# Own staging rows for the single-unit expert blocks, and an earlier index cast in the expert-output scatter

A Trainium2 kernel in raw Bass, reviewed for correctness before it was run.

## The reference

~~~python
import numpy as np
import jax
import jax.numpy as jnp
def _softmax(x, axis=-1):
    return jax.nn.softmax(x, axis=axis)
def _gelu(x):
    return jax.nn.gelu(x, approximate=True)
def _silu(x):
    return jax.nn.silu(x)
def _sigmoid(x):
    return jax.nn.sigmoid(x)
def _layernorm(x, axis=-1, eps=1e-05):
    m = jnp.mean(x, axis=axis, keepdims=True)
    v = jnp.var(x, axis=axis, keepdims=True)
    return (x - m) / jnp.sqrt(v + eps)
def _scatter_add(tgt, idx, src, axis=0):
    return tgt.at[idx].add(src)
def _segment_sum(src, seg, n):
    return jax.ops.segment_sum(src, seg, n)
kernel_name = 'mk_recurrent_d1_jaxref_r8_073b31'
def setup_inputs(seed: int=0):
    np.random.seed(seed)
    _w = jnp.asarray
    def _L0_attn_setup():
        import jax, jax.numpy as jnp
        import numpy as np
        D_MODEL = 256
        NHEAD = 16
        LN_EPS = 1e-05
        key = jax.random.key(seed)
        ks = jax.random.split(key, 6)
        scale = 1.0 / np.sqrt(D_MODEL)
        return {'x': jax.random.normal(ks[0], (4, 512, D_MODEL), dtype=jnp.float32), 'Wq': jax.random.normal(ks[1], (D_MODEL, D_MODEL), dtype=jnp.float32) * scale, 'Wv': jax.random.normal(ks[2], (D_MODEL, D_MODEL), dtype=jnp.float32) * scale, 'Wg': jax.random.normal(ks[3], (D_MODEL, D_MODEL), dtype=jnp.float32) * scale, 'Wo': jax.random.normal(ks[4], (D_MODEL, D_MODEL), dtype=jnp.float32) * scale, 'beta': jnp.full((NHEAD,), -0.2, dtype=jnp.float32), 'ln_g': jnp.ones((D_MODEL,), dtype=jnp.float32), 'ln_b': jnp.zeros((D_MODEL,), dtype=jnp.float32)}
    _L0_attn_in = _L0_attn_setup()
    def _L0_ffn_setup():
        import jax, jax.numpy as jnp
        import numpy as np
        NUM_EXPERTS = 8
        TOP_K = 2
        key = jax.random.key(seed)
        ks = jax.random.split(key, 5)
        B, L, D, H = (2, 256, 256, 512)
        return {'layer_input': jax.random.normal(ks[0], (B, L, D), jnp.float32), 'router_weight': jax.random.normal(ks[1], (NUM_EXPERTS, D), jnp.float32) * 0.02, 'w_in': jax.random.normal(ks[2], (NUM_EXPERTS, 2 * H, D), jnp.float32) * 0.02, 'w_out': jax.random.normal(ks[3], (NUM_EXPERTS, D, H), jnp.float32) * 0.02, 'bias': jax.random.normal(ks[4], (D,), jnp.float32) * 0.02}
    _L0_ffn_in = _L0_ffn_setup()
    _d = {'L0_attn_x': _L0_attn_in['x'], 'L0_attn_Wq': _L0_attn_in['Wq'], 'L0_attn_Wv': _L0_attn_in['Wv'], 'L0_attn_Wg': _L0_attn_in['Wg'], 'L0_attn_Wo': _L0_attn_in['Wo'], 'L0_attn_beta': _L0_attn_in['beta'], 'L0_attn_ln_g': _L0_attn_in['ln_g'], 'L0_attn_ln_b': _L0_attn_in['ln_b'], 'L0_ffn_router_weight': _L0_ffn_in['router_weight'], 'L0_ffn_w_in': _L0_ffn_in['w_in'], 'L0_ffn_w_out': _L0_ffn_in['w_out'], 'L0_ffn_bias': _L0_ffn_in['bias']}
    _x0 = _d['L0_attn_x']
    _d['L0_attn_x'] = jax.random.normal(jax.random.fold_in(jax.random.key(seed), 1), (8, 512, 256), dtype=_x0.dtype)
    del _x0
    return _d
def reference(L0_attn_x, L0_attn_Wq, L0_attn_Wv, L0_attn_Wg, L0_attn_Wo, L0_attn_beta, L0_attn_ln_g, L0_attn_ln_b, L0_ffn_router_weight, L0_ffn_w_in, L0_ffn_w_out, L0_ffn_bias):
    def _L0_attn_ref(x, Wq, Wv, Wg, Wo, beta, ln_g, ln_b):
        import jax, jax.numpy as jnp
        import numpy as np
        D_MODEL = 256
        NHEAD = 16
        LN_EPS = 1e-05
        B, S, D = x.shape
        H = NHEAD
        Dh = D // H
        q = (x @ Wq).reshape(B, S, H, Dh)
        v = (x @ Wv).reshape(B, S, H, Dh)
        lam = jax.nn.sigmoid(beta)[None, :, None]
        v_t = jnp.moveaxis(v, 1, 0)
        def step(prev, vt):
            new = lam * prev + vt
            return (new, new)
        _, rest = jax.lax.scan(step, v_t[0], v_t[1:])
        states = jnp.concatenate([v_t[:1], rest], axis=0)
        states = jnp.moveaxis(states, 0, 1)
        y = (q * states).reshape(B, S, D)
        mu = jnp.mean(y, axis=-1, keepdims=True)
        var = jnp.var(y, axis=-1, keepdims=True)
        y = (y - mu) * jax.lax.rsqrt(var + LN_EPS) * ln_g + ln_b
        gate = jax.nn.silu(x @ Wg)
        y = y * gate
        return y @ Wo
    def _L0_ffn_ref(layer_input, router_weight, w_in, w_out, bias):
        import jax, jax.numpy as jnp
        import numpy as np
        NUM_EXPERTS = 8
        TOP_K = 2
        B, L, D = layer_input.shape
        x = layer_input.reshape(-1, D)
        T = x.shape[0]
        logits = (x @ router_weight.T).astype(jnp.float32)
        top_vals, top_idx = jax.lax.top_k(logits, TOP_K)
        top_gates = jax.nn.softmax(top_vals, axis=1).astype(x.dtype)
        dense_gates = jnp.zeros((T, NUM_EXPERTS), x.dtype)
        dense_gates = dense_gates.at[jnp.arange(T)[:, None], top_idx].set(top_gates)
        def expert_step(acc, ew):
            wi, wo, g = ew
            h = x @ wi.T
            a, b = jnp.split(h, 2, axis=-1)
            o = jax.nn.silu(a) * b @ wo.T
            return (acc + g[:, None] * o, None)
        acc, _ = jax.lax.scan(expert_step, jnp.zeros_like(x), (w_in, w_out, dense_gates.T))
        return acc.reshape(B, L, D) + bias
    x = L0_attn_x
    xn = _layernorm(x, axis=-1)
    s = _L0_attn_ref(xn, L0_attn_Wq, L0_attn_Wv, L0_attn_Wg, L0_attn_Wo, L0_attn_beta, L0_attn_ln_g, L0_attn_ln_b)
    g = _silu(_L0_ffn_ref(xn, L0_ffn_router_weight, L0_ffn_w_in, L0_ffn_w_out, L0_ffn_bias))
    x = x + s * g
    return x
_drawn_inputs = setup_inputs
def setup_inputs(seed=0):
    import zlib
    import numpy as np
    out = dict(_drawn_inputs(seed))
    spreads = {'L0_attn_beta': (-0.20000000298023224, 0.6),
     'L0_attn_ln_g': (1.0, 0.6),
     'L0_attn_ln_b': (0.0, 0.8)}
    factors = {'L0_attn_Wq': 6.976,
     'L0_attn_Wv': 6.883,
     'L0_attn_Wg': 7.312,
     'L0_attn_Wo': 6.877,
     'L0_ffn_router_weight': 8.0,
     'L0_ffn_w_in': 8.0,
     'L0_ffn_w_out': 8.0,
     'L0_ffn_bias': 37.82}
    for name, (base, spread) in spreads.items():
        noise = np.random.default_rng([zlib.crc32(name.encode()), seed]).standard_normal(out[name].shape)
        drawn = base * np.exp(spread * noise) if base else spread * noise
        out[name] = jnp.asarray(drawn.astype(out[name].dtype))
    for name, factor in factors.items():
        out[name] = (out[name] * factor).astype(out[name].dtype)
    return out
~~~

## The kernel before

This version passed the check below.

Parts that the change does not touch are left out, as marked.

~~~python
from contextlib import ExitStack
import numpy as np
import concourse.bass as bass
from concourse import mybir
F32, F16, I32 = mybir.dt.float32, mybir.dt.float16, mybir.dt.int32
ALU, ACT, AX = mybir.AluOpType, mybir.ActivationFunctionType, mybir.AxisListType
P = 128
B, S, D = 8, 512, 256
T = B * S
NT = T // P
KD = D // P
TPC = S // P
CH = B
NH = 16
E, HID, TOPK = 8, 512, 2
KH = HID // P
BLOCK = 256
SB = BLOCK // P
PAIRS = TOPK * T // BLOCK
SINGLES = E - 1
BLOCKS = PAIRS + SINGLES
LATE_PAIRS = 4
FIRST_ONE = PAIRS - LATE_PAIRS
PAST_ONES = FIRST_ONE + SINGLES
UNIT_ROWS = P
LIST = PAIRS + E
REGION = T + BLOCK
SLOTS = E * REGION + BLOCK
META = 4
ROW = D + META
EW = KD * 2 * HID + KH * D
W_CHUNKS = CH - 2
PIECES = 4
PIECE = E * EW // (W_CHUNKS * PIECES)
STAGES = 4
X_EARLY = 7
AHEAD = 4
GROUPS = 2
GT = NT // GROUPS
GC = CH // GROUPS
WSCALE = 16.0
EPS = 1e-5
MASKED = -3.0e38
ROWS_OUT = T + P
N_SCATTERS = TOPK * NT
SCATTERS_FIRST = 14
SCATTERS_IN = (9, 9, 8, 8, 8, 8, 0, 0)
POOL_ADDS = (1, 3, 5)
# ... lines 49 to 53 left out
def is_one(b):
    return isinstance(b, int) and FIRST_ONE <= b < PAST_ONES
def units(b):
    return 1 if is_one(b) else SB
def pair_no(b):
    return b - SINGLES if isinstance(b, int) and b >= PAST_ONES else b
def listed(b):
    return PAIRS + b - FIRST_ONE if is_one(b) else pair_no(b)
def pair_two_back(b):
    if isinstance(b, int) and b in (PAST_ONES, PAST_ONES + 1):
        return FIRST_ONE - 1 - (FIRST_ONE - 1 - b) % 2
    return b - 2
def metas_upto(b, i):
    if not isinstance(b, int):
        return (b * 8 + 16) if i == 0 else (b * 8 + 8)
    return 16 * sum(not is_one(a) for a in range(i, b + 1, 2))
def units_before(b, i):
    if not isinstance(b, int):
        return b if i == 0 else b - 1
    return sum(units(a) for a in range(i, b, 2))
def units_upto(b, i):
    if not isinstance(b, int):
        return b + 2 if i == 0 else b + 1
    return sum(units(a) for a in range(i, b + 1, 2))
def scatters_other(b, i):
    if not isinstance(b, int):
        return b if i == 0 else b + 1
    return sum(units(a) for a in range(1 - i, b, 2))
def build(nc, x, wq, wv, wg, wo, beta, ln_g, ln_b, router, w_exp, bias, out):
    ctx = ExitStack()
    with ctx:
        def sb(name, shape, dt=F32):
            return ctx.enter_context(nc.sbuf_tensor(name, shape, dt))
        def sem(name):
            return ctx.enter_context(nc.semaphore(name))
        slots_dram = nc.dram_tensor("slots_dram", (SLOTS, ROW), F32).ap()
        y_dram = nc.dram_tensor("y_dram", (ROWS_OUT, D), F32).ap()
        w_raw = sb("w_raw", [P, E * EW])
        w_hi = w_raw[:, 0:E * EW // 2].bitcast(F16)
        w_lo = w_raw[:, E * EW // 2:E * EW].bitcast(F16)
        xst = w_raw[:, E * EW - NT * D:E * EW].rearrange("p (t d) -> p t d", d=D)
        rows_raw = sb("rows_raw", [P, NT * ROW])
        rows = rows_raw[:, :].rearrange("p (t r) -> p t r", r=ROW)
        xs_raw = sb("xs_raw", [P, NT * D])
        xnT = xs_raw[:, :].bitcast(F16).rearrange("p (c q n) -> p c q n", c=CH, q=2 * KD)
        s_all = xs_raw[:, :].rearrange("p (t d) -> p t d", d=D)
        WORK = 5 * KD * S + STAGES * PIECE
        work = sb("work", [P, WORK])
        at = [0]
        def part(raw, words):
            at[0] += words
            return raw[:, at[0] - words:at[0]]
        def recurrence_buffers(raw):
            n = KD * S
            return (part(raw, n).rearrange("p (m n) -> p m n", m=KD),
                    part(raw, n).rearrange("p (m n) -> p m n", m=KD),
                    part(raw, n // 2).bitcast(F16).rearrange("p (m n) -> p m n", m=KD),
                    part(raw, n // 2).bitcast(F16).rearrange("p (m n) -> p m n", m=KD))
        z = part(work, KD * S).rearrange("p (j d) -> p j d", d=D)
        gate = part(work, KD * S).rearrange("p (m n) -> p m n", m=KD)
        x_early = work[:, at[0]:WORK].rearrange("p (t d) -> p t d", d=D)
        early_buffers = recurrence_buffers(work)
        wst = part(work, STAGES * PIECE).rearrange("p (s n) -> p s n", s=STAGES)
        assert at[0] == WORK and X_EARLY * TPC * D == WORK - 2 * KD * S
        wat_st = work[:, 0:4 * KD * D].rearrange("p (a k d) -> p a k d", a=4, k=KD)
        at[0] = 0
        slot_in = [part(rows_raw, SB * D).rearrange("p (s d) -> p s d", d=D) for _ in range(2)]
        split16 = [part(rows_raw, SB * D).bitcast(F16).rearrange("p (s h d) -> p s h d", s=SB, h=2)
                   for _ in range(2)]
        meta_in = [part(rows_raw, SB * META).rearrange("p (s r) -> p s r", r=META) for _ in range(2)]
        xT = [part(rows_raw, KD * BLOCK).bitcast(F16).rearrange("p (q n) -> p q n", q=2 * KD)
              for _ in range(2)]
        sil = [part(rows_raw, 2 * BLOCK).rearrange("p (m n) -> p m n", m=2) for _ in range(2)]
        g32 = [part(rows_raw, 2 * BLOCK).rearrange("p (m n) -> p m n", m=2) for _ in range(2)]
        g_hi = [part(rows_raw, KH * BLOCK // 2).bitcast(F16).rearrange("p (m n) -> p m n", m=KH)
                for _ in range(2)]
        g_lo = [part(rows_raw, KH * BLOCK // 2).bitcast(F16).rearrange("p (m n) -> p m n", m=KH)
                for _ in range(2)]
        ys = [part(rows_raw, SB * D).rearrange("p (s d) -> p s d", d=D) for _ in range(2)]
        is_first, gate_c, dest_f = [[part(rows_raw, SB) for _ in range(2)] for _ in range(3)]
        dest = [part(rows_raw, SB).bitcast(I32) for _ in range(2)]
        one_in = part(rows_raw, SINGLES * META).rearrange("p (n r) -> p n r", r=META)
        one_first, one_gate = [part(rows_raw, SINGLES) for _ in range(2)]
        one_dest = part(rows_raw, SINGLES).bitcast(I32)
        behind_cast = part(rows_raw, 2)
        assert at[0] <= NT * ROW
        at[0] = 0
        res = [part(w_raw, TPC * D).rearrange("p (t d) -> p t d", t=TPC) for _ in range(CH)]
        x_late = part(w_raw, (CH - X_EARLY) * TPC * D).rearrange("p (t d) -> p t d", d=D)
        assert at[0] <= E * EW
        def x_of(c):
            return (x_early[:, c * TPC:(c + 1) * TPC, :] if c < X_EARLY else
                    x_late[:, (c - X_EARLY) * TPC:(c - X_EARLY + 1) * TPC, :])
        at[0] = (E - 3) * EW // 2
        def routing(shape, dims, dt=F32, words=None):
            a = part(w_raw, (words or int(np.prod(shape))))
            a = a.bitcast(dt) if dt is not F32 else a
            return a.rearrange(f"p ({' '.join(dims)}) -> p {' '.join(dims)}", **dict(zip(dims, shape)))
        by_tile, by_expert = ((NT, E), "te"), ((GROUPS, E, GT), "get")
        e_of, lg, lg2, cand = [routing(*by_tile) for _ in range(4)]
        oh = [routing(*by_tile) for _ in range(TOPK)]
        run, slot_of = [routing(*by_expert) for _ in range(2)]
        seg = routing((E, GT), "et")
        chosen = routing(*by_expert, dt=F16, words=E * NT // 2)
# ... lines 158 to 180 left out
        neg_half = sb("neg_half", [P, TPC])
        spare = sb("spare", [P, 7])
        bn = [sb(f"bn{i}", [P, TPC, 6]) for i in range(AHEAD)]
        mv = [sb(f"mv{i}", [P, TPC, 2]) for i in range(AHEAD)]
# ... lines 185 to 190 left out
        bankA, bankB, bankC, bankD = [
            ctx.enter_context(nc.psum_tensor(f"bank{n}", [P, 2, 512], F32)) for n in "ABCD"]
        AB = [bankA, bankB]
# ... lines 194 to 231 left out
        one_h_ps, one_sil, one_g, one_gt_ps, one_g_hi, one_split = map(
            sem, ("one_h_ps", "one_sil", "one_g", "one_gt_ps", "one_g_hi", "one_split"))
        meta_ready, one_meta_loaded, one_meta_ready, dest_ready = map(
            sem, ("meta_ready", "one_meta_loaded", "one_meta_ready", "dest_ready"))
        y_scattered = [sem(f"y_scattered{i}") for i in range(2)]
        y_loaded = [sem(f"y_loaded{c}") for c in range(CH)]
        moe_silu, gated, dve_added, pool_added = map(sem, ("moe_silu", "gated", "dve_added", "pool_added"))
# ... lines 239 to 246 left out
        def _(sp):
            def load_x(g):
                for i in range(2):
                    if not isinstance(g, int) or g >= 2:
                        sp.wait_ge(x_loaded[i], g * 8)
                    sp.dma_start(xst[:, bass.ds(g * TPC + i * TPC, TPC), :],
                                 x_v[:, bass.ds(g * TPC + i * TPC, TPC), :]).then_inc(x_loaded[i], 16)
            repeat(sp, 2, CH, 2, load_x)
            def load_w(c):
                for i in range(PIECES):
                    if not isinstance(c, int) or c * PIECES + i >= STAGES:
                        sp.wait_ge(w_lo_ready, c * PIECES + (i + 1 - STAGES))
                    sp.dma_start(wst[:, i % STAGES, :], w_exp_v[:, bass.ds(c * PIECES + i, 1), :].rearrange(
# ... lines 260 to 282 left out
            def load_meta(b, i):
                if not isinstance(b, int) or b >= 2:
                    sp.wait_ge(meta_ready, pair_no(pair_two_back(b)) + 1)
                row = sp.value_load(blk_row[0:1, bass.ds(listed(b), 1)], min_val=0, max_val=E * REGION // P)
                sp.dma_start(meta_in[i], slots_v[:, bass.ds(row, SB), D:ROW]).then_inc(meta_loaded[i], 16)
            def transpose_slots(b, i):
                sp.wait_ge(slot_lo_ready, b + 1)
                if not isinstance(b, int):
                    sp.wait_ge(h_ps, b * 2 - 2)
                elif is_one(b - 2):
                    sp.wait_ge(one_h_ps, b - 1 - FIRST_ONE)
                elif b >= 2:
                    sp.wait_ge(h_ps, pair_no(b - 2) * 2 + 2)
                if not isinstance(b, int) or 2 <= b < BLOCKS - 2:
                    load_slots(b + 2, i)
                for s in range(units(b)):
# ... lines 299 to 309 left out
            def next_slots(b, i):
                transpose_slots(b, i)
                if not isinstance(b, int) or b >= 3 and not is_one(b - 1):
                    load_meta(b - 1, 1 - i)
            def two(b):
                next_slots(b, 0)
                next_slots(b + 1, 1)
                for c in range(b - 2, min(b, X_EARLY)) if isinstance(b, int) and b >= 2 else ():
                    if c == 0:
                        sp.wait_ge(w_lo_ready, W_CHUNKS * PIECES)
                        sp.wait_ge(o_ps, CH)
                    tiles = slice(c * TPC, (c + 1) * TPC)
                    sp.dma_start(x_early[:, tiles, :].rearrange("p t d -> p (t d)"), x_again[:, c, :])\
                      .then_inc(x_early_loaded, 16)
                for n in range(b - 2, min(b, SINGLES)) if isinstance(b, int) else ():
                    row = sp.value_load(blk_row[0:1, PAIRS + n:PAIRS + n + 1], min_val=0,
                                        max_val=E * REGION // P)
                    sp.dma_start(one_in[:, n:n + 1, :], slots_v[:, bass.ds(row, 1), D:ROW])\
                      .then_inc(one_meta_loaded, 16)
            for b in range(2, X_EARLY + 3, 2):
                two(b)
            with sp.Fori(X_EARLY + 3, FIRST_ONE - 3, 2) as b:
                two(b)
            for b in range(FIRST_ONE - 2, BLOCKS):
                next_slots(b, b % 2)
            load_meta(BLOCKS - 1, (BLOCKS - 1) % 2)
            sp.wait_ge(y_ps, BLOCKS)
            sp.dma_start(flat(x_late), x_again[:, X_EARLY, :]).then_inc(x_late_loaded, 16)
            for i in range(2):
                sp.wait_ge(y_scattered[i], 16 * units_before(BLOCKS, i))
            for c in range(CH):
                sp.dma_start(flat(res[c]), y_v[:, c, :]).then_inc(y_loaded[c], 16)
# ... lines 342 to 350 left out
        def _(pool):
# ... lines 352 to 360 left out
            pool.memset(neg_half[:, :], -0.5)
            pool.memset(spare[:, :], 0.0)
            pool.memset(ident32[:, :], 0.0)
            pool.memset(not_before[:, :], -1.0)
# ... lines 365 to 370 left out
            def rstd(i, var_ready, count, out_ready):
                pool.wait_ge(var_ready, count)
                if out_ready is x_rstd:
                    pool.tensor_scalar(stat[i][:, 2, :], mv[i][:, :, 0], -1.0, None, ALU.mult)
                    step(pool.tensor_scalar(stat[i][:, 0, :], mv[i][:, :, 1], EPS, None, ALU.add))
                step(pool.tensor_tensor(stat[i][:, 1, :], stat[i][:, 0, :], neg_half[:, :], ALU.pow))
                pool.tensor_tensor(stat[i][:, 2, :], stat[i][:, 2, :], stat[i][:, 1, :],
# ... lines 378 to 384 left out
            for a, pairs, odds in ((pair_of, (0, [[1, PAIRS]]), (PAIRS, [[1, E // 2], [0, 2]])),
                                   (odd_of, (SINGLES, [[1, PAIRS]]), (0, [[1, E]])),
                                   (unit_of, (0, [[SB, PAIRS]]), (SB * PAIRS, [[1, E]]))):
                for part_of, (first, pattern) in ((a[:, 0:PAIRS], pairs), (a[:, PAIRS:LIST], odds)):
                    pool.iota(part_of, pattern, base=first, channel_multiplier=0,
                              allow_small_or_imprecise_dtypes=True)
            step(pool.memset(n_pair[:, E:E + 1], 0.0))
# ... lines 392 to 400 left out
            scatters = [(pos_i[k][:, t:t + 1], rows[:, t, :]) for t in range(NT) for k in range(TOPK)]
            def scatter(first, end):
                for a in range(first, end):
                    slot, row = scatters[a]
                    if a % (TOPK * GT) == 0:
                        pool.wait_ge(routed, a // (TOPK * GT) + 1)
                    pool.indirect_dma_start(
                        out=slots_dram, out_offset=bass.IndirectOffsetOnAxis(slot, 0),
                        in_=row, in_offset=None,
                        bounds_check=SLOTS - 1, oob_is_err=False).then_inc(rows_scattered, 16)
            done = SCATTERS_FIRST
            scatter(0, done)
            for c in range(CH):
                if c >= 1:
                    pool.wait_ge(z_ready, c)
                rstd(0, y_var, c + 1, y_rstd)
                end = done + SCATTERS_IN[c]
                scatter(done, end)
                done = end
            n_meta = n[0]
            def meta(b, i, first):
                pool.wait_ge(meta_loaded[i], metas_upto(b, i))
                if not first:
                    pool.wait_ge(y_sb, pair_two_back(b) + 1)
                steps = n_meta + (b - SINGLES + 1 if isinstance(b, int) and b >= PAST_ONES else b) * 3
                e_b = blk_e[:, bass.ds(listed(b), 1)].to_broadcast([P, SB])
                pool.tensor_tensor(is_first[i][:, :], meta_in[i][:, :, 0], e_b, ALU.subtract)\
                    .then_inc(pool_step, 1)
                pool.wait_ge(pool_step, steps + 1)
                pool.tensor_tensor(spare[:, i:i + 1], spare[:, 6:7], spare[:, 6:7], ALU.add)
                pool.tensor_scalar(is_first[i][:, :], is_first[i][:, :], 0.0, None, ALU.is_equal)\
                    .then_inc(pool_step, 1)
                pool.wait_ge(pool_step, steps + 2)
                pool.tensor_tensor(gate_c[i][:, :], meta_in[i][:, :, 1], is_first[i][:, :], ALU.mult)\
                    .then_inc(pool_step, 1)
                pool.wait_ge(pool_step, steps + 3)
                pool.tensor_tensor(gate_c[i][:, :], gate_c[i][:, :], meta_in[i][:, :, 2], ALU.add)
                pool.tensor_copy(dest_f[i][:, :], meta_in[i][:, :, 3]).then_inc(meta_ready, 1)
            def meta_ones():
                pool.wait_ge(one_meta_loaded, 16 * SINGLES)
                before = n_meta + 3 * FIRST_ONE
                pool.tensor_tensor(one_first, one_in[:, :, 0], blk_e[:, PAIRS:BLOCKS], ALU.subtract)\
                    .then_inc(pool_step, 1)
                pool.wait_ge(pool_step, before + 1)
                pool.tensor_scalar(one_first, one_first, 0.0, None, ALU.is_equal).then_inc(pool_step, 1)
                pool.wait_ge(pool_step, before + 2)
                pool.tensor_tensor(one_gate, one_in[:, :, 1], one_first, ALU.mult).then_inc(pool_step, 1)
                pool.wait_ge(pool_step, before + 3)
                pool.tensor_tensor(one_gate, one_gate, one_in[:, :, 2], ALU.add)
                pool.tensor_copy(one_dest, one_in[:, :, 3]).then_inc(one_meta_ready, 1)
            def scatter_y(b, i, first=False):
                ones = is_one(b)
                pool.wait_ge(y_sb, b + 1)
                if first:
                    pool.wait_ge(y_started, 16 * (NT // (2 * TPC) + 1))
                else:
                    pool.wait_ge(y_scattered[1 - i], 16 * scatters_other(b, i))
                if not ones:
                    pool.wait_ge(meta_ready, pair_no(b) + 1)
                    if not isinstance(b, int) or b >= 2:
                        pool.wait_ge(y_scattered[i], 16 * units_before(b, i))
                    pool.tensor_tensor(spare[:, 2 + i:3 + i], spare[:, 6:7], spare[:, 6:7], ALU.add)
                    pool.tensor_copy(dest[i][:, :], dest_f[i][:, :]).then_inc(dest_ready, 1)
                    pool.wait_ge(dest_ready, pair_no(b) + 1)
                    pool.tensor_tensor(behind_cast[:, i:i + 1], spare[:, 6:7], spare[:, 6:7], ALU.add)
                for s in range(units(b)):
                    to = one_dest[:, b - FIRST_ONE:b - FIRST_ONE + 1] if ones else dest[i][:, s:s + 1]
                    pool.indirect_dma_start(
                        out=y_dram, out_offset=bass.IndirectOffsetOnAxis(to, 0),
                        in_=ys[i][:, (b - FIRST_ONE) // 2 % 2 if ones else s, :], in_offset=None,
                        bounds_check=ROWS_OUT - 1,
                        oob_is_err=True, compute_op=ALU.add).then_inc(y_scattered[i], 16)
            pool.wait_ge(rows_scattered, 16 * N_SCATTERS)
            meta(0, 0, True)
            meta(1, 1, True)
            scatter_y(0, 0, True)
            with pool.Fori(2, FIRST_ONE - 1, 2) as b:
                meta(b, 0, False)
                scatter_y(b - 1, 1)
                meta(b + 1, 1, False)
                scatter_y(b, 0)
            meta_ones()
            scatter_y(FIRST_ONE - 1, 1)
            pool.wait_ge(one_meta_ready, 1)
            for b in range(FIRST_ONE, BLOCKS):
                scatter_y(b, b % 2)
                if PAST_ONES <= b + 2 < BLOCKS:
                    meta(b + 2, b % 2, False)
            for c in POOL_ADDS:
                pool.wait_ge(x_early_loaded, 16 * X_EARLY)
                pool.wait_ge(gated, c + 1)
                pool.tensor_tensor(flat(res[c]), flat(res[c]), flat(x_of(c)), ALU.add).then_inc(pool_added, 1)
        @block.scalar
        def _(act):
            act.dma_start(rt_st[:, :, :], router).then_inc(rt_loaded, 16)
            for n, a in enumerate((wq, wv, wg, wo)):
                act.dma_start(wat_st[:, n, :, :], a.rearrange("(k p) d -> p k d", p=P))\
                   .then_inc(wat_loaded, 16)
            for n, a in enumerate((beta, ln_g, ln_b)):
                act.dma_start(cols[:, n, :], a).then_inc(cols_loaded, 16)
            act.wait_ge(consts, 2)
            act.activation(spare[:, 3:4], spare[:, 2:3], ACT.Silu)
            act.wait_ge(rt_loaded, 16)
            act.activation(rt[:, :, 0, :], rt_st[:, :, :], ACT.Copy, scale=WSCALE).then_inc(rt_hi, 1)
            def norm_x(g):
                i = g % AHEAD
                act.wait_ge(x_rstd, g + 1)
                for j in range(g * TPC, (g + 1) * TPC):
                    last = act.activation(rows[:, j, 0:D], xst[:, j, :], ACT.Identity,
                                          bias=stat[i][:, 2, j % TPC:j % TPC + 1],
                                          scale=stat[i][:, 1, j % TPC:j % TPC + 1])
                last.then_inc(x_norm, 1)
# ... lines 513 to 533 left out
            def affine(c, buffers=early_buffers):
                _, w, _, _ = buffers
                act.wait_ge(zt_ps, c)
                if not isinstance(c, int) or c >= 2:
                    act.wait_ge(p_lo_ready, KD * (c - 1))
                for m in range(KD):
                    act.activation(w[:, m, :], bankD[:, m, :], ACT.Identity, bias=cols[:, 2, m:m + 1],
                                   scale=cols[:, 1, m:m + 1]).then_inc(w_ready, 1)
            def split_p(c, buffers=early_buffers):
                _, w, p_hi, _ = buffers
                if not isinstance(c, int) or c >= 2:
                    act.wait_ge(o_ps, c - 1)
                for m in range(KD):
# ... lines 547 to 557 left out
            def recur(c, convert=True, last=False):
                later = not isinstance(c, int) or c >= 1
                if last:
                    act.wait_ge(rows_scattered, 16 * N_SCATTERS)
# ... lines 562 to 582 left out
            def high_slots(b, i):
                act.wait_ge(slot_loaded[i], b * 8 + 16 if i == 0 else b * 8 + 8)
                if not isinstance(b, int) or b >= 2:
                    act.wait_ge(xt_loaded[i], 16 * units_before(b, i))
                act.activation(split16[i][:, 0:units(b), 0, :], slot_in[i][:, 0:units(b), :], ACT.Copy)\
                   .then_inc(slot_hi_ready, 1)
            def half(b, i, j, before):
                n = units(b) * P
                q = pair_no(b) * 2 + j
                act.wait_ge(h_ps, q + 1)
                if isinstance(b, int) and b == PAST_ONES:
                    act.wait_ge(one_g, SINGLES)
                elif before >= 1:
                    act.wait_ge(g_ready, q - 1)
                act.activation(sil[j][:, :, 0:n], AB[j][:, :, 0:n], ACT.Silu,
# ... lines 598 to 603 left out
            def halves(b, i, before):
                half(b, i, 0, before)
                if not isinstance(b, int) or b + 2 < BLOCKS:
                    high_slots(b + 2, i)
                half(b, i, 1, before)
# ... lines 609 to 619 left out
            keep_s(CH)
            with act.Fori(2, FIRST_ONE - 3, 2) as b:
                halves(b, 0, 2)
                halves(b + 1, 1, 2)
            for b in range(FIRST_ONE - 2, FIRST_ONE):
                halves(b, b % 2, 2)
            for n in range(SINGLES):
                b, i = FIRST_ONE + n, (FIRST_ONE + n) % 2
                act.wait_ge(one_h_ps, n + 1)
                if n < 2:
                    act.wait_ge(g_ready, 2 * FIRST_ONE - 1 + n)
                else:
                    act.wait_ge(one_g, n - 1)
# ... lines 633 to 647 left out
        def _(dve):
# ... lines 649 to 710 left out
            def place(g):
# ... lines 712 to 723 left out
                dve.wait_ge(th_ready, g + 1)
                dve.tensor_scalar(rows[:, tiles, D + 1], th[:, tiles], 1.0 / WSCALE, None, ALU.mult)
                dve.tensor_scalar(rows[:, tiles, D + 2], th[:, tiles], -0.5 / WSCALE, 0.5 / WSCALE,
                                  ALU.mult, ALU.add).then_inc(routed, 1)
# ... lines 728 to 742 left out
            def count_blocks():
                step(dve.tensor_tensor(n_e[:, :], run[:, 0, :, GT - 1], run[:, 1, :, GT - 1], ALU.add))
                step(dve.tensor_scalar(n_blk_i[:, :], n_e[:, :], float(UNIT_ROWS - 1), None, ALU.add))
                step(dve.tensor_single_scalar(n_blk_i[:, :], n_blk_i[:, :], UNIT_ROWS.bit_length() - 1,
                                              ALU.logical_shift_right))
# ... lines 748 to 756 left out
            def list_blocks():
# ... lines 758 to 761 left out
                def each_expert(a):
                    return a.unsqueeze(2).to_broadcast(by_block)
                step(dve.tensor_scalar(no_pair[:, 0:1], pair_end[:, E - 1:E], -1.0, None, ALU.mult))
                dve.tensor_scalar(odd_of[:, 0:PAIRS], odd_of[:, 0:PAIRS], no_pair[:, 0:1], None, ALU.add)
                step(dve.tensor_scalar(no_pair[:, 1:2], no_pair[:, 0:1], float(PAIRS), 0.0, ALU.add, ALU.min))
                step(dve.tensor_scalar(no_pair[:, 1:2], no_pair[:, 1:2], 2.0, None, ALU.mult))
                step(dve.tensor_scalar(odd_of[:, PAIRS:LIST], odd_of[:, PAIRS:LIST], no_pair[:, 1:2], None,
                                       ALU.add))
                dve.tensor_scalar(pair_step[:, :], n_pair[:, 0:E], -2.0, rows_e, ALU.mult, ALU.add)
# ... lines 771 to 800 left out
            def recur(c, convert=True, final=False):
                states, _, _, _ = early_buffers
                later = not isinstance(c, int) or c >= 1
                dve.wait_ge(v_ps, c + 1)
                if later:
# ... lines 806 to 809 left out
                last.then_inc(states_ready, 1)
                if not later:
                    count(1)
                    count_blocks()
# ... lines 814 to 840 left out
                if later:
                    dve.wait_ge(y_rstd, c)
                dve.memset(spare[:, 4:5], 0.0)
                for j in range(TPC):
                    last = dve.bn_aggr(mv[0][:, j, :], bn[0][:, j, :])
                last.then_inc(yaggr_done, 1)
                dve.wait_ge(yaggr_done, c + 1)
                dve.wait_ge(z_ready, c) if later else dve.wait_ge(x_norm, CH)
                dve.tensor_scalar(stat[0][:, 2, :], mv[0][:, :, 0], -1.0, None, ALU.mult)
                dve.tensor_scalar(stat[0][:, 0, :], mv[0][:, :, 1], EPS, None, ALU.add).then_inc(y_var, 1)
                if isinstance(c, int) and c == 1:
                    list_blocks()
            def times_gate(c):
                _, w, _, _ = early_buffers
                for m in range(KD):
                    dve.wait_ge(w_ready, KD * (c - 1) + m + 1)
                    if m == 0:
                        dve.wait_ge(gate_ready, c)
                    dve.tensor_tensor(w[:, m, :], w[:, m, :], gate[:, m, :], ALU.mult).then_inc(p_ready, 1)
            def low_p(c):
                _, w, p_hi, p_lo = early_buffers
                for m in range(KD):
                    dve.wait_ge(p_hi_ready, KD * (c - 1) + m + 1)
                    dve.tensor_tensor(p_lo[:, m, :], w[:, m, :], p_hi[:, m, :], ALU.subtract)\
                       .then_inc(p_lo_ready, 1)
            def low_slots(b, i):
                dve.wait_ge(slot_hi_ready, b + 1)
                dve.tensor_tensor(split16[i][:, 0:units(b), 1, :], slot_in[i][:, 0:units(b), :],
                                  split16[i][:, 0:units(b), 0, :], ALU.subtract).then_inc(slot_lo_ready, 1)
            recur(0, False)
            recur(1)
            with dve.Fori(2, W_CHUNKS + 1, 1) as c:
                recur(c)
            recur(CH - 1, False, final=True)
            def half(b, i, j):
                n = units(b) * P
                q = pair_no(b) * 2 + j
                dve.wait_ge(sil_ready, q + 1)
                if isinstance(b, int) and b == PAST_ONES:
                    dve.wait_ge(one_gt_ps, SINGLES)
                dve.scalar_tensor_tensor(g32[j][:, :, 0:n], sil[j][:, :, 0:n], 1.0 / WSCALE,
                                         AB[j][:, :, BLOCK:BLOCK + n],
                                         ALU.mult, ALU.mult).then_inc(g_ready, 1)
                dve.wait_ge(g_hi_ready, q + 1)
                dve.tensor_tensor(g_lo[i][:, 2 * j:2 * j + 2, 0:n], g32[j][:, :, 0:n],
                                  g_hi[i][:, 2 * j:2 * j + 2, 0:n], ALU.subtract).then_inc(g_split, 1)
            def gate_y(b, i, first):
                dve.wait_ge(y_ps, b + 1)
                ones = is_one(b)
                n = b - FIRST_ONE if ones else 0
                if ones:
                    dve.wait_ge(one_meta_ready, 1)
                else:
                    dve.wait_ge(meta_ready, pair_no(b) + 1)
                if not first:
                    dve.wait_ge(y_scattered[i], 16 * units_before(b - 2 if n >= 2 else b, i))
                gates = one_gate[:, n:n + 1] if ones else gate_c[i]
                for s in range(units(b)):
                    last = dve.tensor_scalar(ys[i][:, n // 2 % 2 if ones else s, :],
                                             bankD[:, i, s * D:s * D + D], gates[:, s:s + 1], None, ALU.mult)
                last.then_inc(y_sb, 1)
            def halves(b, i):
                half(b, i, 0)
                if not isinstance(b, int) or b + 2 < BLOCKS:
                    low_slots(b + 2, i)
                half(b, i, 1)
            half(0, 0, 0)
            half(0, 0, 1)
            times_gate(CH)
            low_p(CH)
            low_slots(2, 0)
            half(1, 1, 0)
            half(1, 1, 1)
            low_slots(3, 1)
            gate_y(0, 0, True)
            with dve.Fori(2, FIRST_ONE - 3, 2) as b:
                halves(b, 0)
                gate_y(b - 1, 1, False)
                halves(b + 1, 1)
                gate_y(b, 0, False)
            for b in range(FIRST_ONE - 2, FIRST_ONE):
                halves(b, b % 2)
                gate_y(b - 1, (b - 1) % 2, False)
            for n in range(SINGLES):
                b, i = FIRST_ONE + n, (FIRST_ONE + n) % 2
                dve.wait_ge(one_sil, n + 1)
                if n >= 2:
                    dve.wait_ge(one_gt_ps, n - 1)
                dve.scalar_tensor_tensor(flat(g32[i]), flat(sil[i]), 1.0 / WSCALE, AB[i][:, 1, :],
                                         ALU.mult, ALU.mult).then_inc(one_g, 1)
                low_slots(b + 2, i)
                gate_y(b - 1, 1 - i, False)
                dve.wait_ge(one_g_hi, n + 1)
                dve.tensor_tensor(g_lo[i][:, :, 0:P], gt_ps(i), g_hi[i][:, :, 0:P], ALU.subtract)\
                   .then_inc(one_split, 1)
            for b in range(PAST_ONES, BLOCKS):
                halves(b, b % 2)
                gate_y(b - 1, (b - 1) % 2, False)
            gate_y(BLOCKS - 1, (BLOCKS - 1) % 2, False)
            def finish(c):
                dve.wait_ge(moe_silu, c + 1)
# ... lines 942 to 952 left out
            for c in range(CH):
                finish(c)
                if c >= 1 and c - 1 not in POOL_ADDS:
                    add_x(c - 1)
            add_x(CH - 1)
        @block.tensor
        def _(pe):
# ... lines 960 to 1030 left out
            def recur(c, last=False):
                states, _, _, _ = early_buffers
                later = not isinstance(c, int) or c >= 1
                if later:
                    pe.wait_ge(prod_ready, c)
                project(bankB, 0, c).then_inc(q_ps, 1)
                if later:
                    transpose_z(c)
                if not isinstance(c, int) or c >= 2:
                    pe.wait_ge(s_ready, c - 1)
                if later:
# ... lines 1042 to 1049 left out
                y_t.then_inc(yt_ps, 1)
                if not last:
                    pe.wait_ge(states_ready, c + 1)
                    project(bankA, 1, c + 1).then_inc(v_ps, 1)
# ... lines 1054 to 1062 left out
            def slots_here(b, i):
                pe.wait_ge(xt_loaded[i], 16 * units_upto(b, i))
            def hidden(b, i, j, off, first):
                if isinstance(b, int) and b == PAST_ONES:
                    pe.wait_ge(one_g, SINGLES - (FIRST_ONE + SINGLES - 1 - j) % 2)
                elif not first:
                    pe.wait_ge(g_ready, pair_no(b) * 2 - 1 + j)
                for m in (2 * j, 2 * j + 1):
                    for half in range(2):
# ... lines 1072 to 1077 left out
                last.then_inc(h_ps, 1)
            def outputs(b, i, off, first):
                if is_one(b):
                    pe.wait_ge(one_split, b - FIRST_ONE + 1)
                else:
                    pe.wait_ge(g_split, pair_no(b) * 2 + 2)
                if first:
                    pe.wait_ge(w_ready, KD * CH)
# ... lines 1086 to 1119 left out
            def row_hidden(n, i, off):
                if n < 2:
                    pe.wait_ge(g_ready, 2 * FIRST_ONE - 1 + n)
                else:
                    pe.wait_ge(one_g, n - 1)
# ... lines 1125 to 1151 left out
_OUT_SHAPE = (B, S, D)
def kernel(L0_attn_x, L0_attn_Wq, L0_attn_Wv, L0_attn_Wg, L0_attn_Wo, L0_attn_beta, L0_attn_ln_g,
# ... lines 1154 to 1175 left out
    args = [nc.dram_tensor(k, v.shape, mybir.dt.from_np(v.dtype), kind="ExternalInput").ap()
            for k, v in arrays.items()]
    out = nc.dram_tensor("out", (T, D), F32, kind="ExternalOutput").ap()
# ... lines 1179 to 1182 left out
~~~

## The change

The seven single-unit blocks each get their own output row in `ones_y`, laid over the part of `work` that held `z` and `gate`. VectorE then no longer waits for earlier scatters before gating a single, and the late pairs wait only for the last pair that used the same `ys` buffer. On GpSimd the conversion of destination indices to int32 moves ahead of the wait for the gated rows, so less work stands between `y_sb` and the scatter.

~~~diff
--- before.py
+++ after.py
@@ -111,8 +111,9 @@
                     part(raw, n // 2).bitcast(F16).rearrange("p (m n) -> p m n", m=KD))
         z = part(work, KD * S).rearrange("p (j d) -> p j d", d=D)
         gate = part(work, KD * S).rearrange("p (m n) -> p m n", m=KD)
         x_early = work[:, at[0]:WORK].rearrange("p (t d) -> p t d", d=D)
+        ones_y = work[:, 0:SINGLES * D].rearrange("p (n d) -> p n d", d=D)
         early_buffers = recurrence_buffers(work)
         wst = part(work, STAGES * PIECE).rearrange("p (s n) -> p s n", s=STAGES)
         assert at[0] == WORK and X_EARLY * TPC * D == WORK - 2 * KD * S
         wat_st = work[:, 0:4 * KD * D].rearrange("p (a k d) -> p a k d", a=4, k=KD)
@@ -449,26 +450,30 @@
                 pool.tensor_tensor(one_gate, one_gate, one_in[:, :, 2], ALU.add)
                 pool.tensor_copy(one_dest, one_in[:, :, 3]).then_inc(one_meta_ready, 1)
             def scatter_y(b, i, first=False):
                 ones = is_one(b)
+                if not ones:
+                    pool.wait_ge(meta_ready, pair_no(b) + 1)
+                    if not isinstance(b, int):
+                        pool.wait_ge(y_scattered[i], 16 * units_before(b, i))
+                    elif b >= 2:
+                        pool.wait_ge(y_scattered[i], 16 * units_upto(pair_two_back(b), i))
+                    pool.tensor_tensor(spare[:, 2 + i:3 + i], spare[:, 6:7], spare[:, 6:7], ALU.add)
+                    pool.tensor_copy(dest[i][:, :], dest_f[i][:, :]).then_inc(dest_ready, 1)
+                    pool.wait_ge(dest_ready, pair_no(b) + 1)
+                    pool.tensor_tensor(behind_cast[:, i:i + 1], spare[:, 6:7], spare[:, 6:7], ALU.add)
                 pool.wait_ge(y_sb, b + 1)
                 if first:
                     pool.wait_ge(y_started, 16 * (NT // (2 * TPC) + 1))
                 else:
                     pool.wait_ge(y_scattered[1 - i], 16 * scatters_other(b, i))
                 if not ones:
-                    pool.wait_ge(meta_ready, pair_no(b) + 1)
-                    if not isinstance(b, int) or b >= 2:
-                        pool.wait_ge(y_scattered[i], 16 * units_before(b, i))
-                    pool.tensor_tensor(spare[:, 2 + i:3 + i], spare[:, 6:7], spare[:, 6:7], ALU.add)
-                    pool.tensor_copy(dest[i][:, :], dest_f[i][:, :]).then_inc(dest_ready, 1)
-                    pool.wait_ge(dest_ready, pair_no(b) + 1)
                     pool.tensor_tensor(behind_cast[:, i:i + 1], spare[:, 6:7], spare[:, 6:7], ALU.add)
                 for s in range(units(b)):
                     to = one_dest[:, b - FIRST_ONE:b - FIRST_ONE + 1] if ones else dest[i][:, s:s + 1]
                     pool.indirect_dma_start(
                         out=y_dram, out_offset=bass.IndirectOffsetOnAxis(to, 0),
-                        in_=ys[i][:, (b - FIRST_ONE) // 2 % 2 if ones else s, :], in_offset=None,
+                        in_=ones_y[:, b - FIRST_ONE, :] if ones else ys[i][:, s, :], in_offset=None,
                         bounds_check=ROWS_OUT - 1,
                         oob_is_err=True, compute_op=ALU.add).then_inc(y_scattered[i], 16)
             pool.wait_ge(rows_scattered, 16 * N_SCATTERS)
             meta(0, 0, True)
@@ -891,13 +896,14 @@
                 if ones:
                     dve.wait_ge(one_meta_ready, 1)
                 else:
                     dve.wait_ge(meta_ready, pair_no(b) + 1)
-                if not first:
-                    dve.wait_ge(y_scattered[i], 16 * units_before(b - 2 if n >= 2 else b, i))
+                if not first and not ones:
+                    dve.wait_ge(y_scattered[i], 16 * units_upto(pair_two_back(b), i) if isinstance(b, int) else
+                                16 * units_before(b, i))
                 gates = one_gate[:, n:n + 1] if ones else gate_c[i]
                 for s in range(units(b)):
-                    last = dve.tensor_scalar(ys[i][:, n // 2 % 2 if ones else s, :],
+                    last = dve.tensor_scalar(ones_y[:, n, :] if ones else ys[i][:, s, :],
                                              bankD[:, i, s * D:s * D + D], gates[:, s:s + 1], None, ALU.mult)
                 last.then_inc(y_sb, 1)
             def halves(b, i):
                 half(b, i, 0)
~~~

## The check

The check is the build for the chip, then a run in the instruction-level simulator with its race detector on. The run must end, and the outputs must be finite and agree with the reference within bounds. The ways it can end:

A. it passes
B. a data race: two accesses to the same memory (SBUF, PSUM or DRAM) that nothing orders, a PSUM bank conflict among them
C. a semaphore race: a wait that different increments can meet, or an increment or clear that is not ordered with a wait and can change what the wait sees
D. deadlock or hang: instructions wait on each other for ever, whether the build finds the cycle, the simulator stops, or the run times out
E. NaN or inf turns up in an output or on the way
F. wrong values: finite, but they differ from the reference by more than the check allows
G. a read of memory that was never written or still holds another tile's data, or an access out of bounds
H. the build refuses the kernel: no space, an operand or instruction that the hardware rules do not allow, or a check of the builder such as low-precision accumulation
I. the chip stops the program with an error

## The review, before the run

Constants: PAIRS = 32, SINGLES = 7, FIRST_ONE = 28, PAST_ONES = 35, BLOCKS = 39.

**The aliased buffer.** `ones_y` is `work[:, 0:1792]`. `z` is words 0–1023 and `gate` is 1024–2047. `x_early` starts at 2048, so the x reloads cannot touch it. The `at` counter is unchanged, so the later assert still holds.
- The last reader of `z` is the TensorE transpose. It leads through `zt_ps` to ScalarE's `affine`, then through `w_ready` to VectorE's `times_gate(CH)`.
- The last reader of `gate` is `times_gate(CH)`, on VectorE itself. Its `p_ready` leads to ScalarE, and `low_p(CH)` waits on `p_hi_ready`. Both happen long before `gate_y(28)`.
- `wat_st` belongs to the start of the kernel. No visible late code uses these words.

**Singles.** Each n in 0–6 writes `ones_y[:, n, :]` once, on all 128 partitions. The scatter reads the same row after `pool.wait_ge(y_sb, b + 1)`. No row is used twice, so dropping the scatter wait is sound. The source is still [P, 256], and `is_one` is false for a loop variable.

**Late pairs on `ys`.** Singles no longer touch `ys`.
- `pair_two_back(35)` = 27 and `pair_two_back(36)` = 26, with matching parity.
- `units_upto(27, 1)` = 14·2 = 28 and `units_upto(26, 0)` = 28, so both waits are for 448.
- For 37 the count is 28 + 3 + 2 = 33. For 38 it is 28 + 4 + 2 = 34. Both equal the old values.
- For b < 28, `units_upto(b-2, i)` equals `units_before(b, i)`. Loop trips keep the old formula.

**Could other increments meet 448?** DMAs sharing a semaphore are dangerous if a later one can fill the count. Here scatter 28 waits for all odd scatters through 27, and scatter 29 waits for all even ones through 28. So 29 cannot increment `y_scattered[1]` before 27 has landed. The even side works the same way. The old code already had such a wait: `gate_y(30)` waited for 448 while scatter 28 could be in flight.

**`dest` and `dest_f`.** The cast now precedes the `y_sb` wait.
- The old `dest[i]` is last read by the DMAs of the previous pair of that parity, which the moved `y_scattered[i]` wait covers.
- `dest_f[i]` comes from `meta`, covered by `meta_ready`. It is overwritten only by a later `meta`, after the cast has passed `dest_ready`.
- The scatter reads `dest` after that same wait.

**Deadlock.** The moved waits depend on `meta` and scatters that GpSimd has already issued. VectorE waits for strictly less than before. `pool_step`, `dest_ready` and `y_sb` counts are unchanged.

**DRAM accumulation.** The `scatters_other` wait still stands before every later block's DMAs, so accumulating blocks stay serialised. Block 0 still waits for `y_started`.

**Least trusted place.** For a pair, `behind_cast[:, i:i + 1]` is now written twice by GpSimd. Only waits on `y_sb` and `y_scattered[1 - i]` (for block 0, `y_started`) lie between. The first write increments nothing, and neither wait depends on it, so only program order separates the writes.

Both write the same zero sum to the same partitions, and nobody reads the cell. The GPSIMD Engine Reference says each core starts its next instruction after finishing its own share. It places the hazard where another core's partitions are read. This is a same-core write after write, so values are safe. A detector that demands a semaphore even for this pair would report a race. Writes of the same cell in successive calls are separated by `dest_ready` waits.

**Numerics and initialisation.** The products are the same and only the destination moves. Every scattered row is written first.

A 0.62, B 0.27, C 0.04, D 0.02, E 0.005, F 0.02, G 0.01, H 0.01, I 0.005.

Forecast: A

## The result

The version failed with a data race.

~~~text
RaceCondition: Single-core race (core 0)
WRITE(rows_raw) without proper synchronization with prior op WRITE(rows_raw) which is Pool instruction #153, but this WRITE is only synchronized with Pool instructions through #152.
Prior Instruction I-1570 :  PL TensorTensor wait:S[dest_ready]>=1 out=[dt.float32@rows_raw_set+8273:[[8320, 128], [1, 1]]] in=[dt.float32@spare_set+6:[[7, 128], [1, 1]], dt.float32@spare_set+6:[[7, 128], [1, 1]]] op=AluOpType.add 
Current Instruction I-1573 :  PL TensorTensor wait:S[y_started]>=80 out=[dt.float32@rows_raw_set+8273:[[8320, 128], [1, 1]]] in=[dt.float32@spare_set+6:[[7, 128], [1, 1]], dt.float32@spare_set+6:[[7, 128], [1, 1]]] op=AluOpType.add 
~~~

## The repair

A later version passed the same check. Against the failing version:

~~~diff
--- before.py
+++ after.py
@@ -454,19 +454,18 @@
                 if not ones:
                     pool.wait_ge(meta_ready, pair_no(b) + 1)
                     if not isinstance(b, int):
                         pool.wait_ge(y_scattered[i], 16 * units_before(b, i))
                     elif b >= 2:
                         pool.wait_ge(y_scattered[i], 16 * units_upto(pair_two_back(b), i))
                     pool.tensor_tensor(spare[:, 2 + i:3 + i], spare[:, 6:7], spare[:, 6:7], ALU.add)
                     pool.tensor_copy(dest[i][:, :], dest_f[i][:, :]).then_inc(dest_ready, 1)
                     pool.wait_ge(dest_ready, pair_no(b) + 1)
-                    pool.tensor_tensor(behind_cast[:, i:i + 1], spare[:, 6:7], spare[:, 6:7], ALU.add)
                 pool.wait_ge(y_sb, b + 1)
                 if first:
                     pool.wait_ge(y_started, 16 * (NT // (2 * TPC) + 1))
                 else:
                     pool.wait_ge(y_scattered[1 - i], 16 * scatters_other(b, i))
                 if not ones:
                     pool.tensor_tensor(behind_cast[:, i:i + 1], spare[:, 6:7], spare[:, 6:7], ALU.add)
                 for s in range(units(b)):
                     to = one_dest[:, b - FIRST_ONE:b - FIRST_ONE + 1] if ones else dest[i][:, s:s + 1]
~~~

## Why

The edit moved the index cast ahead of the `y_sb` wait and took the spacer write along. It also left a copy of the spacer at the old place. For a pair block, `scatter_y` then ran `pool.tensor_tensor(behind_cast[:, i:i + 1], spare[:, 6:7], spare[:, 6:7], ALU.add)` twice on one cell.

The address in the message identifies the buffer. The parts of `rows_raw` add up to 8208 words through `ys`. The `is_first`, `gate_c` and `dest_f` buffers bring it to 8220, `dest` to 8224, `one_in` to 8252, `one_first` and `one_gate` to 8266, and `one_dest` to 8273. So `rows_raw_set+8273` is `behind_cast[:, 0:1]`, the column for i = 0.

The waits identify the call. `dest_ready` >= 1 is `pair_no(0) + 1`. `y_started` >= 80 is 16 * (32 // 8 + 1), which in the printed code only the `first` branch uses. Both instructions therefore belong to `scatter_y(0, 0, True)`.

The order in that call runs as follows.

1. The cast `pool.tensor_copy(dest[i][:, :], dest_f[i][:, :]).then_inc(dest_ready, 1)` completes, and Pool waits for it. This fits the "through #152" in the message, although the message does not name #152.
2. The first spacer write is issued as #153 and carries no `then_inc`.
3. Pool waits for `y_sb` and `y_started`. `y_sb` comes from `gate_y`, whose printed wait on Pool for block 0 is `meta_ready`, raised earlier. The producer of `y_started` is in lines left out, and the message shows that its wait does not cover #153 either.
4. The second spacer write hits the same cell. The detector does not accept Pool's program order as an ordering, so it reports the pair.

The same two lines run for every later pair block. There the waits between are `y_sb` and `y_scattered[1 - i]`, whose DMAs were issued before the first spacer. Each of those calls would be expected to be reported too; this was not seen, since the message names one pair.

Before the change there was one such write per call. The next write of the same column came in a later pair block, behind a `dest_ready` wait on a later Pool instruction.

The repair deletes the first spacer line and nothing else. One write per call remains, after the `y_sb` and scatter waits. This removes the conflicting pair itself and is no mere masking: the deleted write put the same value in a cell that no printed line reads.

The other edits survive unchanged in the version that passed: the `ones_y` rows, the smaller waits in `gate_y`, the earlier cast and the `units_upto(pair_two_back(b), i)` wait. They are not enough to cause the failure.

The evidence does not settle what the spacer is for, nor whether deleting the second copy instead would also pass (not run).

## On a chip

On the printed code no harm is to be expected: both writes put the same sum of `spare[:, 6:7]` into the same partitions, and no printed line reads `behind_cast`, so their order cannot change a result. The Trainium skill's GPSIMD Engine Reference does say that consecutive Pool instructions are not a barrier between cores, but its stale-read case needs data written by a different core, and here each core rewrites its own partitions. No chip run is shown.

## The review in hindsight

The review found the exact pair of writes, called it the least trusted place, and stated that "A detector that demands a semaphore even for this pair would report a race." It then forecast A, with B at 0.27.

The step that went wrong is the one from "This is a same-core write after write, so values are safe." to the forecast A. The sentence itself stands, but it answers whether a chip would compute wrong values. The check also runs a race detector, and the review had just established that "only program order separates the writes". It gave the greater weight, without a printed ground, to the detector accepting program order on Pool for this pair.

The printed code pointed the other way. In `meta`, every Pool instruction that rewrites or reads what the Pool instruction before it wrote is preceded by a wait, as in `pool.wait_ge(pool_step, steps + 3)` before `gate_c` is rewritten. The cast is likewise followed by `pool.wait_ge(dest_ready, pair_no(b) + 1)`. In the kernel before, the spacer ran once per call. Code that passed the same check and paid for a semaphore at each such step suggests that program order was not enough.

The rest held: the `ones_y` overlay, the 448 counts, the `dest` reuse and the absence of a deadlock are all kept in the version that passed.

## What to carry to other kernels

When a block of instructions is moved across waits, check that no copy of an instruction stays at the old place, scratch and spacer writes included. For every two writes of one cell by the same engine other than TensorE, find an explicit drain between them or the semaphore increment that the second waits for, directly or through another engine that waited for it and then made the increment the second waits for, on the first write itself or on a later compute instruction of that engine (an increment by a nop or a DMA issued after the write does not by itself show that the write is done); the detector here did not accept program order on Pool. A write whose value nobody uses still counts in the race check, so judge "harmless on the chip" and "passes the check" separately.
